# A change to a kernel

A Trainium2 kernel in raw Bass. Each change is traced through the code before it is run; then its result is given, and at the end why.

## The inputs

From the reference program:

~~~python
kernel_name = 'mk_adaln_d1_jaxref_r4_e579e9'
~~~

The reference program's inputs, by name, type and shape:

~~~text
L0_attn_x: float32 [4, 2048, 256]
L0_attn_w_in: float32 [768, 256]
L0_attn_kernel_offsets: float32 [16, 16]
L0_attn_kernel_amplitudes: float32 [16, 16]
L0_attn_kernel_sharpness: float32 [16, 16]
L0_ffn_w_gate: float32 [704, 256]
L0_ffn_w_up: float32 [704, 256]
L0_ffn_w_down: float32 [256, 704]
L0_c: float32 [4, 256]
L0_wmod: float32 [256, 1536]
~~~

## The kernel

This version passes the check below. Parts that the changes do not touch are left out, as marked.

~~~python
import concourse.bass as bass
from concourse import mybir
from contextlib import ExitStack
P = 128
HD = 16
BLOCK = 16
VW = 32
CH = 512
PARTS = 3
Q_PARTS = (0, 0, 1, 1, 0, 2)
K_PARTS = (0, 1, 0, 1, 2, 0)
STACK = len(Q_PARTS) * HD
SHIFT_ROWS = 2
LO_SCALE = 2.0 ** 11
def adaln_block_kernel(nc, x_in, w_in, offs, amps, sharp, w_gate, w_up, w_down, c_in, wmod, out):
    fp32, bf16, fp16, i32 = mybir.dt.float32, mybir.dt.bfloat16, mybir.dt.float16, mybir.dt.int32
    ALU, ACT, AX = mybir.AluOpType, mybir.ActivationFunctionType, mybir.AxisListType
    B, L, D = x_in.shape
    H, KG = offs.shape
    FF = w_gate.shape[0]
    NT = L // P
    NC = L // CH
    TPC = CH // P
# ... lines 24 to 27 left out
    GW = G2 // P
# ... lines 29 to 41 left out
    with ctx:
        def sem(name):
            return ctx.enter_context(nc.semaphore(name))
        def held(stack):
            return lambda name, shape, dt: stack.enter_context(nc.sbuf_tensor(name, shape, dt))
        def psum(stack):
            return lambda name, shape, dt: stack.enter_context(nc.psum_tensor(name, shape, dt))
        START = 2
        ready = lambda i: i + START + 1
        free2 = lambda i: i + START - 1
        free1 = lambda i: i + START
        def chain(eng, done, base):
            count = [0]
            def link(ins):
                count[0] += 1
                ins.then_inc(done, 1)
                eng.wait_ge(done, base + count[0])
                return count[0]
            return link
# ... lines 61 to 66 stand in the diff
        ln_tmp = keep("ln_tmp", [P, 5, T], fp32)
        rstd = keep("rstd", [P, T], fp32)
        nmr = keep("nmr", [P, T], fp32)
        wguT = keep("wguT", [P, FC, 2 * FF], fp32)
        wdT = keep("wdT", [P, FT, D], fp32)
        def ln_statistics(dve, link, s_var, s_sqrt, turn):
# ... lines 73 to 79 left out
            nc.vector.scalar_tensor_tensor(out=var, in0=sq, scalar=0.25, in1=m2,
                                           op0=ALU.mult, op1=ALU.add).then_inc(s_var, 1)
# ... lines 82 to 98 left out
        with ExitStack() as st:
# ... lines 100 to 109 left out
            s_xin = sem("s_xin")
            s_win = sem("s_win")
            s_small = sem("s_small")
            s_consts = sem("s_consts")
            s_pool1 = sem("s_pool1")
            s_dve1 = sem("s_dve1")
            s_silu = sem("s_silu")
            s_rep = sem("s_rep")
            s_modp = sem("s_modp")
            s_modr = sem("s_modr")
            s_grel = sem("s_grel")
            s_gexp = sem("s_gexp")
            s_gout = sem("s_gout")
            s_var = sem("s_var")
# ... lines 124 to 130 stand in the diff
            s_fte = sem("s_fte")
            s_fload = sem("s_fload")
            s_fq = sem("s_fq")
            with ExitStack() as st1:
                sb1, ps1 = held(st1), psum(st1)
                NG = H * KG
                rel_i = sb1("rel_i", [P, GW], i32)
                rel = sb1("rel", [P, GW], fp32)
                par = sb1("par", [P, 3, NG], fp32)
                bump = sb1("bump", [P, NG, GW], fp32)
                bump2 = sb1("bump2", [P, NG, GW], fp32)
# ... lines 142 to 147 stand in the diff
                    @block.sync
                    def _(sp):
                        with sp.Fori(0, B) as b:
                            for q in range(NC):
                                sp.dma_start(X[:, bass.ds(b * NT + q * TPC, TPC), :],
                                             x_in[bass.ds(b, 1), q * CH:(q + 1) * CH, :].rearrange(
                                                 "a (t p) d -> p (a t) d", p=P)).then_inc(s_xin, 16)
                    @block.scalar
                    def _(act):
                        act.dma_start(par[:, 0, :], offs.rearrange("h k -> (h k)").partition_broadcast(P)).then_inc(s_small, 16)
                        act.dma_start(par[:, 1, :], sharp.rearrange("h k -> (h k)").partition_broadcast(P)).then_inc(s_small, 16)
                        act.dma_start(par[:, 2, :], amps.rearrange("h k -> (h k)").partition_broadcast(P)).then_inc(s_small, 16)
                        with nc.allow_non_contiguous_dma(reason="1024 values of c"):
                            for f in range(FC):
                                act.dma_start(c_raw[:, f, :], c_in[:, f * P:(f + 1) * P].rearrange(
                                    "b p -> p b")).then_inc(s_small, 16)
                        act.dma_start(w_raw[:], w_in.rearrange("(t p) d -> p t d", p=P)).then_inc(s_win, 16)
                        act.dma_start(wmod_sb[:], wmod.rearrange("(f p) n -> p f n", p=P)).then_inc(s_win, 16)
                        act.wait_ge(s_small, (3 + FC) * 16)
                        nc.scalar.activation(c_act[:], c_raw[:], ACT.Silu).then_inc(s_silu, 1)
                        for t in range(3 * D // P):
                            act.wait_ge(s_wt, t + 1)
                            nc.scalar.copy(winT[:, :, t * P:(t + 1) * P], pt[t % 2][:, :, 0:P]).then_inc(s_wte, 1)
                        act.wait_ge(s_grel, 1)
                        nc.scalar.activation(bump2[:], bump[:], ACT.Exp).then_inc(s_gexp, 1)
                        act.wait_ge(s_var, 1)
                        nc.scalar.activation(ln_tmp[:, 1, :], ln_tmp[:, 4, :], ACT.Sqrt).then_inc(s_sqrt, 1)
                    @block.gpsimd
                    def _(pool):
                        nc.gpsimd.memset(ident[:], 0.0)
                        nc.gpsimd.memset(revid[:], 0.0)
                        nc.gpsimd.iota(rel_i[:], pattern=[[1, GW]], base=-(L - 1), channel_multiplier=GW).then_inc(s_pool1, 1)
                        pool.wait_ge(s_pool1, 1)
                        nc.gpsimd.affine_select(out=ident[:], in_=ident[:], compare_op=ALU.not_equal, fill=1.0,
                                                base=0, pattern=[[-1, P]], channel_multiplier=1)
                        nc.gpsimd.affine_select(out=revid[:], in_=revid[:], compare_op=ALU.not_equal, fill=1.0,
                                                base=-(P - 1), pattern=[[1, P]], channel_multiplier=1).then_inc(s_consts, 1)
                    @block.vector
                    def _(dve):
                        link = chain(dve, s_dve1, 0)
                        dve.wait_ge(s_silu, 1)
                        nc.vector.tensor_copy(c_rep[:], c_act[:].unsqueeze(3).broadcast_to((P, FC, B, P))).then_inc(s_rep, 1)
# ... lines 190 to 194 left out
                        wide = lambda k: par[:, k, :].unsqueeze(2).broadcast_to((P, NG, GW))
                        link(nc.vector.tensor_tensor(bump[:], wide(0), rel[:].unsqueeze(1).broadcast_to((P, NG, GW)), ALU.subtract))
                        link(nc.vector.tensor_tensor(bump2[:], bump[:], wide(1), ALU.mult))
                        nc.vector.tensor_tensor(bump[:], bump2[:], bump[:], ALU.mult).then_inc(s_grel, 1)
                        dve.wait_ge(s_gexp, 1)
                        link(nc.vector.tensor_tensor(bump[:], bump2[:], wide(2), ALU.mult))
# ... lines 201 to 207 stand in the diff
                                dve.wait_ge(s_modp, k + 1)
                                src, dst = pm[k % 2][:, 0, 0:D], mod_row[:, slot, b, :]
                                if fix == "as is":
                                    nc.vector.tensor_copy(dst, src).then_inc(s_modr, 1)
                                elif fix == "one more":
                                    nc.vector.tensor_scalar_add(dst, src, 1.0).then_inc(s_modr, 1)
                                else:
# ... lines 215 to 221 left out
                                    nc.vector.tensor_tensor(dst, sgn[:, 0:D], dst, ALU.mult).then_inc(s_modr, 1)
                                k += 1
                        for piece in range(2):
                            for f in range(FC):
                                dve.wait_ge(s_modp, k + 1)
                                src, dst = pm[k % 2][:, 0, 0:B], mod_col[:, piece, f, :]
                                nc.vector.tensor_scalar_add(dst, src, float(piece)).then_inc(s_modr, 1)
                                k += 1
                        dve.wait_ge(s_xin, 16 * B * NC)
# ... lines 231 to 235 left out
                        dve.wait_ge(s_modr, 4 * B + 2 * FC + T // 2)
                        ln_statistics(dve, link, s_var, s_sqrt, 1)
                    @block.tensor
                    def _(pe):
# ... lines 240 to 259 left out
                        for piece in range(2):
                            for fo in range(FC):
                                pe.wait_ge(s_modr, k - 1)
                                for f in range(FC):
                                    last = nc.tensor.matmul(pm[k % 2][:, 0, 0:B],
                                                            wmod_sb[:, f, piece * D + fo * P:piece * D + (fo + 1) * P],
                                                            c_act[:, f, :], start=(f == 0), stop=(f == FC - 1))
# ... lines 267 to 278 stand in the diff
                DN = 2 * FT * D
                f_raw = sb1("f_raw", [P, FR], fp32)
                f_q = sb1("f_q", [P, FR], fp32)
                f_xn = sb1("f_xn", [P, FR], fp32)
                f_tmp = sb1("f_tmp", [P, FR], fp32)
                f_max = sb1("f_max", [P, FR // BLOCK], fp32)
# ... lines 285 to 296 left out
                with nc.Block() as block:
                    @block.sync
                    def _(sp):
                        sp.wait_ge(s_fz, 1)
                        for which, w in enumerate((w_gate, w_up)):
                            at = which * FT * D
                            full = FT - 1 if FTAIL < P else FT
                            sp.dma_start(f_raw[:, at:at + full * D].rearrange("p (t d) -> p t d", d=D),
                                         w[0:full * P, :].rearrange("(t p) d -> p t d", p=P)).then_inc(s_fload, 16)
                            if FTAIL < P:
                                sp.dma_start(f_raw[0:FTAIL, at + full * D:at + FT * D], w[full * P:FF, :]).then_inc(s_fload, 16)
                        sp.dma_start(f_raw[:, DN:].rearrange("p (t d) -> p t d", d=FF),
                                     w_down.rearrange("(t p) d -> p t d", p=P)).then_inc(s_fload, 16)
                    @block.vector
                    def _(dve):
                        link = chain(dve, s_fdve, 0)
                        nc.vector.memset(f_raw[:], 0.0).then_inc(s_fz, 1)
                        dve.wait_ge(s_fload, 16 * (5 if FTAIL < P else 3))
                        quantise(link, f_raw[:], f_q[:], f_max[:], f_inv[:], f_xn[:], f_tmp[:])
                        dve.sem_inc(s_fq, 1)
                    @block.tensor
                    def _(pe):
                        pe.wait_ge(s_fq, 1)
                        for k, job in enumerate(jobs):
                            if k >= 2:
                                pe.wait_ge(s_fte, k - 1)
                            for f, (src, rows, cols, dst) in enumerate(job):
                                last = nc.tensor.transpose(pf[k % 2][0:cols, f, 0:rows], src, ident[0:rows, 0:rows])
                            last.then_inc(s_ft, 1)
                    @block.scalar
                    def _(act):
                        for k, job in enumerate(jobs):
                            act.wait_ge(s_ft, k + 1)
                            for f, (src, rows, cols, dst) in enumerate(job):
                                last = nc.scalar.copy(dst, pf[k % 2][0:cols, f, 0:rows])
                            last.then_inc(s_fte, 1)
            with ExitStack() as st1:
                sb1, ps1 = held(st1), psum(st1)
# ... lines 335 to 343 left out
                s_hn, s_tp, s_hT, s_v, s_vsb = (sem(n) for n in ("s_hn", "s_tp", "s_hT", "s_v", "s_vsb"))
                s_qk, s_hi, s_rest, s_mid, s_lo = (sem(n) for n in ("s_qk", "s_hi", "s_rest", "s_mid", "s_lo"))
                s_part = [sem(f"s_part{i}") for i in range(2)]
                s_vst = [sem(f"s_vst{i}") for i in range(2)]
                with nc.Block() as block:
                    @block.vector
                    def _(dve):
                        dve.sem_inc(s_rest, START)
                        with dve.Fori(0, B) as b:
                            for q in range(NC):
                                g, u = b * NC + q, q % 2
                                dve.wait_ge(s_tp, free2(g))
# ... lines 356 to 361 left out
                                for m in range(NU):
                                    i = g * NU + m
                                    dve.wait_ge(s_hi, i + 1)
                                    nc.vector.scalar_tensor_tensor(
                                        out=rest[:, m % 2, :], in0=pqk[m % 2][:, :], scalar=(HD ** -0.5 if m < FC else 1.0),
                                        in1=part[:, m % 2, 0, :], op0=ALU.mult, op1=ALU.subtract).then_inc(s_rest, 1)
# ... lines 368 to 371 left out
                    def _(pe):
                        pe.sem_inc(s_tp, START)
                        pe.sem_inc(s_v, START)
                        with pe.Fori(0, B) as b:
                            for q in range(NC):
                                g, u = b * NC + q, q % 2
                                pe.wait_ge(s_hn, g + 1)
                                pe.wait_ge(s_hT, free1(g))
# ... lines 380 to 386 left out
                                pe.wait_ge(s_hT, ready(g))
                                for m in range(NU):
                                    is_k = m >= FC
                                    col = (0 if is_k else 2 * D) + (m % FC) * P
                                    pe.wait_ge(s_rest, free2(g * NU + m))
# ... lines 392 to 395 left out
                                pe.wait_ge(s_vsb, free1(g))
# ... lines 397 to 402 left out
                    def _(act):
# ... lines 404 to 408 left out
                        with act.Fori(0, B) as b:
                            for q in range(NC):
                                g, u = b * NC + q, q % 2
                                act.wait_ge(s_tp, ready(g))
                                act.wait_ge(s_v, free2(g))
# ... lines 414 to 419 left out
                                for m in range(NU):
# ... lines 421 to 423 left out
                                    nc.scalar.mul(part[:, m % 2, 0, :], pqk[m % 2][:, :],
                                                  HD ** -0.5 if m < FC else 1.0).then_inc(s_hi, 1)
                                    act.wait_ge(s_rest, ready(i))
                                    nc.scalar.copy(part[:, m % 2, 1, :], rest[:, m % 2, :]).then_inc(s_mid, 1)
                                act.wait_ge(s_v, ready(g))
# ... lines 429 to 431 left out
                    def _(sp):
                        with sp.Fori(0, B) as b:
                            for q in range(NC):
                                g, u = b * NC + q, q % 2
                                rq = NC - 1 - q
                                for m in range(NU):
                                    scr, at = (q_scr, q) if m < FC else (k_scr, rq)
                                    sp.wait_ge(s_lo, g * NU + m + 1)
                                    f = m % FC
                                    sp.dma_start(scr[bass.ds(b, 1), :, f * P:(f + 1) * P, at * CH:(at + 1) * CH].rearrange(
                                        "a s p c -> p (a s) c"), part[:, m % 2, :, :]).then_inc(s_part[m % 2], 16)
                                sp.wait_ge(s_vsb, ready(g))
                                sp.dma_start(v_scr[bass.ds(b, 1), rq * TPC:(rq + 1) * TPC, :, :].rearrange(
                                    "a t p d -> p (a t) d"), vsb[:, u, :, :]).then_inc(s_vst[u], 16)
                        for i in range(2):
                            sp.wait_ge(s_part[i], 16 * (B * NC * (NU // 2) + 1))
                            sp.wait_ge(s_vst[i], 16 * (B * NC // 2 + 1))
        LEAD = 2
        QUAD = 4
# ... lines 451 to 456 stand in the diff
            max_tab = sb("max_tab", [P, TW], fp16)
            q_st = sb("q_st", [P, 2, L], bf16)
            k_st = sb("k_st", [P, 2, L], bf16)
            v_st = sb("v_st", [P, 2, NT, VW], fp32)
            probs = sb("probs", [P, 2 * QUAD, CH], fp32)
            accT = sb("accT", [P, 2, CH], fp32)
            half_out = sb("half_out", [P, 2, HW], bf16)
            half_max = sb("half_max", [P, 2, TPC, 2], fp32)
# ... lines 465 to 501 stand in the diff
                    pool.wait_ge(s_setup, 1)
                    nc.gpsimd.memset(v_st[:, :, :, HD:HD + 1], 1.0).then_inc(s_setup, 1)
                    pool.wait_ge(s_setup, 2)
                    nc.gpsimd.memset(k_st[STACK:STACK + SHIFT_ROWS, :, :], 1.0)
            with nc.Block() as block:
                @block.sync
                def _(sp):
                    def load_tables(h):
                        for part_no in range(2):
                            sp.dma_start(bias_tab[:, h % 2, part_no, :] if isinstance(h, int) else
                                         bias_tab[:, bass.ds(h % 2, 1), part_no, :].rearrange("p a y -> p (a y)"),
                                         bass.AP(g_scr, (part_no * H + h) * G2, [[1, P], [1, TW]])).then_inc(s_tab, 16)
                    def load_item(h, b, u):
                        for scr, rows, order in ((q_scr, q_st, Q_PARTS), (k_scr, k_st, K_PARTS)):
                            for blk, pt_no in enumerate(order):
                                sp.dma_start(rows[blk * HD:(blk + 1) * HD, u, :],
                                             scr[b, pt_no, bass.ds(h * HD, HD), :]).then_inc(s_stack[u], 16)
                        sp.dma_start(v_st[:, u, :, 0:HD], v_scr[b, :, :, bass.ds(h * HD, HD)].rearrange(
                            "t p d -> p t d")).then_inc(s_stack[u], 16)
                    def store_shift(i, pr, u, c):
                        sp.wait_ge(s_shT, ready(i))
                        for r in range(SHIFT_ROWS):
                            sp.dma_start(q_st[STACK + r:STACK + r + 1, u, c * CH:(c + 1) * CH].rearrange(
                                "a (t p) -> a t p", p=P), shiftT[r * TPC:(r + 1) * TPC, pr, :]).then_inc(s_shrow[pr], 16)
                    def head(h, last):
                        for b in range(B):
# ... lines 528 to 532 left out
                            if not (last and b + 2 >= B):
                                sp.wait_ge(s_log, ready((h * B + b + 1) * NC * NT - 1))
                                sp.wait_ge(s_pv, ready((h * B + b + 1) * NC * NQ - 1))
# ... lines 536 to 539 left out
                    for pr in range(2):
                        sp.sem_inc(s_shrow[pr], 16 * SHIFT_ROWS)
# ... lines 542 to 549 left out
                def _(pe):
                    def max_tile(i, u, c, k):
                        rows = q_st[0:STACK, u, c * CH + k * P:c * CH + (k + 1) * P]
                        for hf in range(2):
                            n = (i * TPC + k) * 2 + hf
                            pe.wait_ge(s_ttr, free2(n))
                            for x in range(HB):
                                at = hf * HW + x * CH
                                last = nc.tensor.matmul(p_max[:, hf, x * CH:(x + 1) * CH], rows,
                                                        k_st[0:STACK, u, at:at + CH], start=True, stop=True)
                            last.then_inc(s_mx, 1)
                    def max_loads(turn, u):
                        pe.wait_ge(s_stack[u], 16 * LOADS * (turn + 1))
# ... lines 563 to 584 stand in the diff
                        if j == 0:
                            pe.wait_ge(s_acc, free1(i))
                        for g in range(QUAD):
                            kt = j * QUAD + g
# ... lines 589 to 599 stand in the diff
                            n = np_ * 2 + u
                            hs = (np_ // (B // 2)) % 2
                            for c in range(NC):
                                i = n * NC + c
                                begins = kind == "first" and u == 0 and c == 0
                                more = kind != "last" or u * NC + c < 2 * NC - LEAD
                                follows = kind != "last" or u * NC + c < 2 * NC - 1
# ... lines 607 to 614 stand in the diff
                                        values_quad(i - 1, u if c else 1 - u, NQ - 1)
                                    if j == 1:
# ... lines 617 to 623 stand in the diff
                                        for k in range(j * TPQ, (j + 1) * TPQ):
                                            max_tile(i + LEAD, mu, mc, k)
                    for s in (s_mx, s_shp, s_log, s_pv, s_po):
                        pe.sem_inc(s, START)
                    max_loads(0, 0)
                    for k in range(TPC):
                        max_tile(0, 0, 0, k)
                    shift_rows(0, 0, True)
                    for k in range(TPC):
                        max_tile(1, 0, 1, k)
                    pair(0, "first")
                    with pe.Fori(1, N // 2 - 1) as np_:
# ... lines 636 to 642 stand in the diff
                        act.wait_ge(s_pv, free2(i * NQ + j))
                        for kt in range(j * QUAD, (j + 1) * QUAD):
                            act.wait_ge(s_log, ready(i * NT + kt))
# ... lines 646 to 652 stand in the diff
                            for c in range(NC):
                                i = (np_ * 2 + u) * NC + c
                                begins = kind == "first" and u == 0 and c == 0
                                for j in range(NQ):
                                    exp_quad(i, j)
# ... lines 658 to 667 left out
                def _(dve):
                    def row_tiles(i, pr, c, ks):
                        for k in ks:
                            for hf in range(2):
                                n = (i * TPC + k) * 2 + hf
                                at = c * CH + k * P + hf * HW
                                dve.wait_ge(s_mx, ready(n))
                                dve.wait_ge(s_ttr, free2(n))
                                dve.sem_inc(s_turn, 1)
                                nc.vector.tensor_tensor_reduce(
                                    out=half_out[:, hf, :], in0=p_max[:, hf, :], in1=max_tab[:, at:at + HW], scale=1.0,
                                    scalar=-3.0e38, op0=ALU.add, op1=ALU.max,
                                    accum_out=half_max[:, pr, k, hf:hf + 1]).then_inc(s_ttr, 1)
                    def shift_parts(i, pr, base):
                        link = chain(dve, s_adve, base)
                        dve.wait_ge(s_ttr, ready((i + 1) * TPC * 2 - 1))
                        link(nc.vector.tensor_tensor(row_max[:, pr, :], half_max[:, pr, :, 0], half_max[:, pr, :, 1], ALU.max))
                        dve.wait_ge(s_shp, free2(i))
                        link(nc.vector.tensor_single_scalar(shift[:, pr, 0, :], row_max[:, pr, :], -1.0, ALU.mult))
                        nc.vector.scalar_tensor_tensor(out=shift[:, pr, 1, :], in0=row_max[:, pr, :], scalar=-1.0,
                                                       in1=shift[:, pr, 0, :], op0=ALU.mult, op1=ALU.subtract).then_inc(s_sh, 1)
                    def copy_shift(i, pr, turn):
# ... lines 690 to 702 stand in the diff
                        src = bias_tab[:, h % 2, 0, :] if isinstance(h, int) else bias_tab[:, bass.ds(h % 2, 1), 0, :].rearrange("p a y -> p (a y)")
                        nc.vector.tensor_copy(max_tab[:, :], src).then_inc(s_maxtab, 1)
                    def pair(np_, kind):
                        for u in range(2):
                            n = np_ * 2 + u
                            for c in range(NC):
                                i = n * NC + c
                                begins = kind == "first" and u == 0 and c == 0
                                more = kind != "last" or u * NC + c < 2 * NC - LEAD
                                follows = kind != "last" or u * NC + c < 2 * NC - 1
                                mc, ahead = (c + LEAD) % NC, (c + LEAD) // NC
                                if more and mc == 0:
                                    table(i + LEAD, (n + ahead) // B)
                                    dve.wait_ge(s_maxtab, n + ahead + 1)
                                for j in range(NQ):
# ... lines 718 to 724 stand in the diff
                                    shift_parts(i + LEAD, c % 2, 2 * (i + LEAD))
                    for s in (s_ttr, s_sh, s_on, s_shT):
                        dve.sem_inc(s, START)
                    table(0, 0)
                    dve.wait_ge(s_maxtab, 1)
                    for i in range(LEAD):
                        row_tiles(i, i % 2, i, range(TPC))
                        shift_parts(i, i % 2, 2 * i)
                        if i == 0:
                            copy_shift(0, 0, 0)
                    pair(0, "first")
# ... lines 736 to 742 stand in the diff
                    with pool.Fori(0, H) as h:
# ... lines 744 to 750 stand in the diff
                                rows = X[:, bass.ds(b * NT + c * TPC, TPC), bass.ds(h * HD, HD)]
                                nc.gpsimd.tensor_tensor(rows, rows, o_g[:, pr, :, :], ALU.add).then_inc(s_xup, 1)
        with ExitStack() as st:
            sb, ps = held(st), psum(st)
            h0 = sb("h0", [P, 2, D], fp32)
# ... lines 756 to 780 left out
            (s_h0, s_h1, s_h2, s_xq, s_xt, s_xqT, s_gu, s_gs, s_hh, s_hq, s_ht, s_hqT,
             s_dn, s_fo, s_fg, s_res, s_fdv, s_bns, s_var2, s_sqrt2, s_adv, s_bdv) = (sem(n) for n in names)
            s_out = [sem(f"s_out{i}") for i in range(2)]
            row = lambda ap: ap.rearrange("p a d -> p (a d)")
            with nc.Block() as block:
                @block.vector
                def _(dve):
                    with dve.Fori(0, T // 2) as t2:
                        for u in range(2):
                            last = nc.vector.bn_stats(row(ln_stat[:, bass.ds(t2 * 2 + u, 1), :]), row(X[:, bass.ds(t2 * 2 + u, 1), :]))
                        last.then_inc(s_bns, 1)
                    dve.wait_ge(s_bns, T // 2)
                    ln_statistics(dve, chain(dve, s_fdv, 0), s_var2, s_sqrt2, 1)
                @block.scalar
                def _(act):
                    act.wait_ge(s_var2, 1)
                    nc.scalar.activation(ln_tmp[:, 1, :], ln_tmp[:, 4, :], ACT.Sqrt).then_inc(s_sqrt2, 1)
# ... lines 798 to 806 left out
            with nc.Block() as block:
                @block.scalar
                def _(act):
                    def turn(t, u, has):
                        if has(2):
                            act.wait_ge(s_h1, free2(t + 2))
                            nc.scalar.activation(h0[:, u, :], row(X[:, bass.ds(t + 2, 1), :]), ACT.Identity,
                                                 bias=nmr[:, bass.ds(t + 2, 1)], scale=rstd[:, bass.ds(t + 2, 1)]).then_inc(s_h0, 1)
                        if has(0):
                            act.wait_ge(s_gu, ready(t))
                            act.wait_ge(s_hh, free2(t))
                            nc.scalar.activation(gs[:, u], p_gu[:, 0:2, 0:HALF], ACT.Silu).then_inc(s_gs, 1)
                        if has(1):
                            act.wait_ge(s_xt, ready(t + 1))
                            act.wait_ge(s_gu, free2(t + 1))
                            nc.scalar.copy(xqT[:, 1 - u], p_xt[:, 0:D].rearrange("p (f c) -> p f c", f=FC)).then_inc(s_xqT, 1)
                        if has(-1):
                            v = 1 - u
                            act.wait_ge(s_ht, ready(t - 1))
                            act.wait_ge(s_dn, free2(t - 1))
# ... lines 827 to 830 left out
                            act.wait_ge(s_dn, ready(t - 1))
                            act.wait_ge(s_fg, free2(t - 1))
# ... lines 833 to 837 left out
                def _(pool):
                    def turn(t, u, has):
                        if has(2):
                            b = (t + 2) // NT
                            pool.wait_ge(s_h0, ready(t + 2))
                            nc.gpsimd.tensor_tensor(h1[:, u, :], h0[:, u, :], row(mod_row[:, CB, bass.ds(b, 1), :]), ALU.mult).then_inc(s_h1, 1)
                            pool.wait_ge(s_h1, ready(t + 2))
                            pool.wait_ge(s_xq, free2(t + 2))
                            nc.gpsimd.tensor_tensor(h2[:, u, :], h1[:, u, :], row(mod_row[:, SB, bass.ds(b, 1), :]), ALU.add).then_inc(s_h2, 1)
                        if has(-1):
                            v, b = 1 - u, (t - 1) // NT
                            pool.wait_ge(s_fo, ready(t - 1))
                            nc.gpsimd.tensor_tensor(fg[:, v, :], fo[:, v, :], row(mod_row[:, GB, bass.ds(b, 1), :]), ALU.mult).then_inc(s_fg, 1)
                            pool.wait_ge(s_fg, ready(t - 1))
                            pool.wait_ge(s_out[v], 16 * ((t - 1) // 2 + 1))
                            nc.gpsimd.tensor_tensor(res[:, v, :], fg[:, v, :], row(X[:, bass.ds(t - 1, 1), :]), ALU.add).then_inc(s_res, 1)
                    for s in (s_h1, s_h2, s_fg, s_res):
                        pool.sem_inc(s, START)
                    for v in range(2):
                        pool.sem_inc(s_out[v], 16)
                    tiles(pool, turn)
                @block.vector
                def _(dve):
# ... lines 861 to 881 left out
                def _(pe):
# ... lines 883 to 917 left out
                def _(sp):
                    with sp.Fori(0, B) as b:
                        for k in range(NT):
                            sp.wait_ge(s_res, ready(b * NT + k))
                            sp.dma_start(out[bass.ds(b, 1), k * P:(k + 1) * P, :].rearrange("a p d -> (a p) d"),
                                         res[:, k % 2, :]).then_inc(s_out[k % 2], 16)
                    for v in range(2):
                        sp.wait_ge(s_out[v], 16 * (T // 2 + 1))
# ... lines 926 to 943 left out
~~~

## The check

Each version is built for the chip and then run in the instruction-level simulator with its race detector on. The run must end, and the outputs must be finite and agree with the reference within bounds. A version can fail by a data race, a semaphore race, a deadlock, NaN or inf, wrong values, a read of memory that it has not written, or a refusal by the build. The simulator fills memory that was never written with NaN and refuses most reads of bytes that still belong to an earlier tile.

## Change 1, to the kernel above

~~~diff
--- before.py
+++ after.py
@@ -61,6 +61,7 @@
         keep = held(ctx)
         X = keep("X", [P, T, D], fp32)
         ident = keep("ident", [P, P], fp32)
+        live = keep("live", [1, H * NC], i32)
         mod_row = keep("mod_row", [P, 4, B, D], fp32)
         GA, SB, CB, GB = range(4)
         ln_stat = keep("ln_stat", [P, T, 6], fp32)
@@ -124,7 +125,7 @@
             s_sqrt = sem("s_sqrt")
             s_wt = sem("s_wt")
             s_wte = sem("s_wte")
-            s_gst = sem("s_gst")
+            s_gst, s_gmt, s_gmd, s_gm = (sem(n) for n in ("s_gst", "s_gmt", "s_gmd", "s_gm"))
             s_fz = sem("s_fz")
             s_fdve = sem("s_fdve")
             s_ft = sem("s_ft")
@@ -142,6 +143,12 @@
                 gval = sb1("gval", [P, H, GW], fp32)
                 glo = sb1("glo", [P, H, GW], fp32)
                 gpart = sb1("gpart", [P, 2, H, GW], fp16)
+                g_abs = sb1("g_abs", [P, H], fp32)
+                g_row = sb1("g_row", [H, P], fp32)
+                g_win = sb1("g_win", [H, NC, NT], fp32)
+                g_bit = sb1("g_bit", [H, NT], fp32)
+                g_word = sb1("g_word", [H, NC], fp32)
+                g_live = sb1("g_live", [H, NC], i32)
                 pm = [ps1(f"pm{i}", [P, 2, CH], fp32) for i in range(2)]
                 pt = [ps1(f"pt{i}", [P, 2, CH], fp32) for i in range(2)]
                 with nc.Block() as block:
@@ -201,7 +208,9 @@
                         link(nc.vector.tensor_reduce(gval[:], bump[:].rearrange("p (h k) w -> p h w k", k=KG), AX.X, ALU.add))
                         link(nc.vector.tensor_copy(gpart[:, 0], gval[:]))
                         link(nc.vector.tensor_tensor(glo[:], gval[:], gpart[:, 0], ALU.subtract))
-                        nc.vector.tensor_single_scalar(gpart[:, 1], glo[:], LO_SCALE, ALU.mult).then_inc(s_gout, 1)
+                        link(nc.vector.tensor_single_scalar(gpart[:, 1], glo[:], LO_SCALE, ALU.mult))
+                        nc.vector.tensor_reduce(g_abs[:], gpart[:].rearrange("p a h w -> p h a w"), AX.XY, ALU.max,
+                                                apply_absolute_value=True).then_inc(s_gout, 1)
                         k = 0
                         for b in range(B):
                             for slot, (piece, fix) in enumerate(((2, "gain"), (3, "as is"), (4, "one more"), (5, "gain"))):
@@ -267,12 +276,32 @@
                                 last.then_inc(s_modp, 1)
                                 k += 1
                 with nc.Block() as block:
+                    @block.tensor
+                    def _(pe):
+                        nc.tensor.transpose(pt[0][0:H, 0, 0:P], g_abs[:], ident[:]).then_inc(s_gmt, 1)
+                    @block.vector
+                    def _(dve):
+                        link = chain(dve, s_gmd, 0)
+                        for kt in range(NT):
+                            nc.vector.memset(g_bit[:, kt:kt + 1], float(2 ** kt))
+                        dve.wait_ge(s_gmt, 1)
+                        link(nc.vector.tensor_copy(g_row[:], pt[0][0:H, 0, 0:P]))
+                        for c in range(NC):
+                            window = bass.AP(g_row, c * CH // GW, [[P, H], [P // GW, NT], [1, (P + CH) // GW]])
+                            last = nc.vector.tensor_reduce(g_win[:, c, :], window, AX.X, ALU.max)
+                        link(last)
+                        link(nc.vector.tensor_single_scalar(g_win[:], g_win[:], 0.0, ALU.is_gt))
+                        link(nc.vector.tensor_tensor(g_win[:], g_win[:], g_bit[:].unsqueeze(1).broadcast_to((H, NC, NT)), ALU.mult))
+                        link(nc.vector.tensor_reduce(g_word[:], g_win[:], AX.X, ALU.add))
+                        nc.vector.tensor_copy(g_live[:], g_word[:]).then_inc(s_gm, 1)
+                with nc.Block() as block:
                     @block.sync
                     def _(sp):
                         for part in range(2):
                             sp.dma_start(g_scr[part].rearrange("h (p w) -> p h w", w=GW),
                                          gpart[:, part]).then_inc(s_gst, 16)
-                        sp.wait_ge(s_gst, 32)
+                        sp.dma_start(live[:].rearrange("a (h c) -> a h c", c=NC), g_live[:]).then_inc(s_gst, 16)
+                        sp.wait_ge(s_gst, 48)
             with ExitStack() as st1:
                 sb1, ps1 = held(st1), psum(st1)
                 FR = 2 * FT * D + FC * FF
@@ -451,6 +480,7 @@
         NQ = NT // QUAD
         TPQ = TPC // NQ if TPC >= NQ else 1
         STEPS = N * NC
+        OT = TPC // 2
         with ExitStack() as st:
             sb, ps = held(st), psum(st)
             bias_tab = sb("bias_tab", [P, 2, 2, TW], fp16)
@@ -465,37 +495,33 @@
             row_max = sb("row_max", [P, 2, TPC], fp32)
             shift = sb("shift", [P, 2, SHIFT_ROWS, TPC], bf16)
             shiftT = sb("shiftT", [SHIFT_ROWS * TPC, 2, P], bf16)
-            den = sb("den", [P, 2, TPC], fp32)
+            den = sb("den", [P, 2, OT], fp32)
+            o_sum = sb("o_sum", [P, 2, OT, HD + 1], fp32)
             o_n = sb("o_n", [P, 2, TPC, HD], fp32)
             o_g = sb("o_g", [P, 2, TPC, HD], fp32)
             ident_bf = sb("ident_bf", [P, P], bf16)
             ident16 = sb("ident16", [P, 2, P], fp16)
-            fold = sb("fold", [P, VW], fp32)
             p_max = ps("p_max", [P, 2, HW], fp32)
             p_log = [ps(f"p_log{i}", [P, CH], fp32) for i in range(2)]
             p_acc = ps("p_acc", [P, CH], fp32)
             p_misc = ps("p_misc", [P, CH], fp32)
-            p_out = p_misc[:, 0:TPC * VW].rearrange("p (t w) -> p t w", w=VW)
+            p_out = p_misc[:, 0:OT * P].rearrange("p (t g w) -> p t g w", g=QUAD, w=VW)
             p_sh = p_misc[0:SHIFT_ROWS * TPC, CH // 2:CH // 2 + P // 2].bitcast(bf16)
-            s_setup, s_setdve = sem("s_setup"), sem("s_setdve")
+            s_setup = sem("s_setup")
             s_tab = sem("s_tab")
             s_stack = [sem(f"s_stack{i}") for i in range(2)]
             s_mx, s_ttr, s_sh, s_shp, s_shT = (sem(n) for n in ("s_mx", "s_ttr", "s_sh", "s_shp", "s_shT"))
             s_shrow = [sem(f"s_shrow{i}") for i in range(2)]
-            s_adve, s_den, s_maxtab, s_turn = sem("s_adve"), sem("s_den"), sem("s_maxtab"), sem("s_turn")
+            s_adve, s_den, s_maxtab, s_turn, s_norm = (sem(n) for n in ("s_adve", "s_den", "s_maxtab", "s_turn", "s_norm"))
             s_log, s_exp, s_pv, s_acc, s_po, s_on, s_xg, s_xup = (
                 sem(n) for n in ("s_log", "s_exp", "s_pv", "s_acc", "s_po", "s_on", "s_xg", "s_xup"))
             LOADS = len(Q_PARTS) + len(K_PARTS) + 1
             with nc.Block() as block:
                 @block.vector
                 def _(dve):
-                    link = chain(dve, s_setdve, 0)
                     nc.vector.tensor_copy(ident_bf[:], ident[:])
                     nc.vector.tensor_copy(ident16[:, 0], ident[:])
                     nc.vector.tensor_single_scalar(ident16[:, 1], ident[:], 1.0 / LO_SCALE, ALU.mult)
-                    link(nc.vector.tensor_tensor(fold[:], ident[:, 0:VW], ident[:, VW:2 * VW], ALU.add))
-                    link(nc.vector.tensor_tensor(fold[:], fold[:], ident[:, 2 * VW:3 * VW], ALU.add))
-                    link(nc.vector.tensor_tensor(fold[:], fold[:], ident[:, 3 * VW:4 * VW], ALU.add))
                 @block.gpsimd
                 def _(pool):
                     nc.gpsimd.memset(v_st[:, :, :, HD:], 0.0).then_inc(s_setup, 1)
@@ -563,22 +589,26 @@
                     def shift_rows(i, pr, begins):
                         pe.wait_ge(s_sh, ready(i))
                         if not begins:
-                            pe.wait_ge(s_on, free1(i - 2))
+                            pe.wait_ge(s_on, ready(2 * (i - 2) - 1))
                         pe.wait_ge(s_shT, free1(i))
                         nc.tensor.transpose(p_sh, shift[:, pr, :, :].rearrange(
                             "p r t -> p (r t)"), ident_bf[:]).then_inc(s_shp, 1)
-                    def logits_quad(i, u, c, j, hs):
+                    def logits_quad(i, u, c, j, hs, word):
                         for kt in range(j * QUAD, (j + 1) * QUAD):
                             n = i * NT + kt
                             bank = p_log[kt % 2][:, :]
+                            keys = k_st[0:STACK + SHIFT_ROWS, u, kt * P:(kt + 1) * P]
+                            queries = q_st[0:STACK + SHIFT_ROWS, u, c * CH:(c + 1) * CH]
+                            y = kt * P + c * CH
                             pe.wait_ge(s_exp, free2(n))
-                            nc.tensor.matmul(bank, k_st[0:STACK + SHIFT_ROWS, u, kt * P:(kt + 1) * P],
-                                             q_st[0:STACK + SHIFT_ROWS, u, c * CH:(c + 1) * CH], start=True, stop=False)
-                            y = kt * P + c * CH
-                            for part_no in range(2):
-                                tab = bias_tab[:, bass.ds(hs, 1), part_no, y:y + CH].rearrange("p a y -> p (a y)")
-                                last = nc.tensor.matmul(bank, ident16[:, part_no], tab, start=False, stop=part_no == 1)
-                            last.then_inc(s_log, 1)
+                            with pe.If((word >> kt) & 1):
+                                nc.tensor.matmul(bank, keys, queries, start=True, stop=False)
+                                for part_no in range(2):
+                                    tab = bias_tab[:, bass.ds(hs, 1), part_no, y:y + CH].rearrange("p a y -> p (a y)")
+                                    last = nc.tensor.matmul(bank, ident16[:, part_no], tab, start=False, stop=part_no == 1)
+                                last.then_inc(s_log, 1)
+                            with pe.Else():
+                                nc.tensor.matmul(bank, keys, queries, start=True, stop=True).then_inc(s_log, 1)
                     def values_quad(i, u, j):
                         n = i * NQ + j
                         pe.wait_ge(s_exp, ready(n * QUAD + QUAD - 1))
@@ -589,11 +619,12 @@
                             last = nc.tensor.matmul(p_acc[g * VW:(g + 1) * VW, :], v_st[:, u, kt, :], probs[:, kt % (2 * QUAD), :],
                                                     start=(j == 0), stop=(j == NQ - 1), tile_position=(0, g * VW))
                         last.then_inc(s_pv, 1)
-                    def out_rows(i, pr):
+                    def out_rows(i, pr, r):
                         pe.wait_ge(s_acc, ready(i))
-                        pe.wait_ge(s_on, free1(i))
-                        for k in range(TPC):
-                            last = nc.tensor.matmul(p_out[:, k, :], accT[:, pr, k * P:(k + 1) * P], fold[:], start=True, stop=True)
+                        pe.wait_ge(s_on, free1(2 * i + r))
+                        for k in range(OT):
+                            t = r * OT + k
+                            last = nc.tensor.transpose(p_misc[:, k * P:(k + 1) * P], accT[:, pr, t * P:(t + 1) * P], ident[:])
                         last.then_inc(s_po, 1)
                     def pair(np_, kind):
                         for u in range(2):
@@ -607,8 +638,9 @@
                                 mc, ahead = (c + LEAD) % NC, (c + LEAD) // NC
                                 mu = (u + ahead) % 2
                                 pe.wait_ge(s_shrow[c % 2], 16 * SHIFT_ROWS * (n * (NC // 2) + c // 2 + 2))
+                                word = pe.value_load(live[0:1, bass.ds((np_ // (B // 2)) * NC + c, 1)], min_val=0, max_val=2 ** NT - 1)
                                 for j in range(NQ):
-                                    logits_quad(i, u, c, j, hs)
+                                    logits_quad(i, u, c, j, hs, word)
                                     if j > 0:
                                         values_quad(i, u, j - 1)
                                     elif not begins:
@@ -617,7 +649,11 @@
                                         if follows:
                                             shift_rows(i + 1, (c + 1) % 2, begins)
                                         if not begins:
-                                            out_rows(i - 1, (c + 1) % 2)
+                                            out_rows(i - 1, (c + 1) % 2, 0)
+                                    if j == 2 and not begins:
+                                        if follows:
+                                            pe.wait_ge(s_shT, ready(i + 1))
+                                        out_rows(i - 1, (c + 1) % 2, 1)
                                     if more:
                                         if j == 0 and mc == 0:
                                             max_loads(np_ + (u + ahead) // 2, mu)
@@ -636,7 +672,8 @@
                         pair(np_, "middle")
                     pair(N // 2 - 1, "last")
                     values_quad(STEPS - 1, 1, NQ - 1)
-                    out_rows(STEPS - 1, (NC - 1) % 2)
+                    for r in range(2):
+                        out_rows(STEPS - 1, (NC - 1) % 2, r)
                 @block.scalar
                 def _(act):
                     def exp_quad(i, j):
@@ -646,7 +683,7 @@
                             nc.scalar.activation(probs[:, kt % (2 * QUAD), :], p_log[kt % 2][:, :], ACT.Exp).then_inc(s_exp, 1)
                     def copy_acc(i, pr):
                         act.wait_ge(s_pv, ready(i * NQ + NQ - 1))
-                        act.wait_ge(s_po, free2(i))
+                        act.wait_ge(s_po, free2(2 * i - 1))
                         nc.scalar.copy(accT[:, pr, :], p_acc[:, :]).then_inc(s_acc, 1)
                     def pair(np_, kind):
                         for u in range(2):
@@ -690,13 +727,18 @@
                         dve.wait_ge(s_shp, ready(i))
                         dve.wait_ge(s_shrow[pr], 16 * SHIFT_ROWS * (turn + 1))
                         nc.vector.tensor_copy(shiftT[:, pr, :], p_sh).then_inc(s_shT, 1)
-                    def normalise(i, pr):
-                        dve.wait_ge(s_po, ready(i))
-                        dve.wait_ge(s_xup, free2(i))
-                        nc.vector.reciprocal(den[:, pr, :], p_out[:, :, HD]).then_inc(s_den, 1)
-                        dve.wait_ge(s_den, i + 1)
-                        nc.vector.tensor_tensor(o_n[:, pr, :, :], p_out[:, :, 0:HD],
-                                                den[:, pr, :].unsqueeze(2).broadcast_to((P, TPC, HD)), ALU.mult).then_inc(s_on, 1)
+                    def normalise(i, pr, r):
+                        n = 2 * i + r
+                        dve.wait_ge(s_po, ready(n))
+                        if r == 0:
+                            dve.wait_ge(s_xup, free2(i))
+                        nc.vector.tensor_reduce(o_sum[:, r], p_out[:, :, :, 0:HD + 1].rearrange("p t g w -> p t w g"),
+                                                AX.X, ALU.add).then_inc(s_on, 1)
+                        dve.wait_ge(s_on, ready(n))
+                        nc.vector.reciprocal(den[:, r, :], o_sum[:, r, :, HD]).then_inc(s_den, 1)
+                        dve.wait_ge(s_den, n + 1)
+                        nc.vector.tensor_tensor(o_n[:, pr, r * OT:(r + 1) * OT, :], o_sum[:, r, :, 0:HD],
+                                                den[:, r, :].unsqueeze(2).broadcast_to((P, OT, HD)), ALU.mult).then_inc(s_norm, 1)
                     def table(i, h):
                         dve.wait_ge(s_tab, 32 * (h + 1))
                         dve.wait_ge(s_ttr, i * TPC * 2 + START)
@@ -718,7 +760,9 @@
                                     if more:
                                         row_tiles(i + LEAD, c % 2, mc, range(j * TPQ, (j + 1) * TPQ))
                                     if j == 1 and not begins:
-                                        normalise(i - 1, (c + 1) % 2)
+                                        normalise(i - 1, (c + 1) % 2, 0)
+                                    if j == 2 and not begins:
+                                        normalise(i - 1, (c + 1) % 2, 1)
                                     if j == 1 and follows:
                                         copy_shift(i + 1, (c + 1) % 2, n * (NC // 2) + (c + 1) // 2)
                                 if more:
@@ -736,7 +780,8 @@
                     with dve.Fori(1, N // 2 - 1) as np_:
                         pair(np_, "middle")
                     pair(N // 2 - 1, "last")
-                    normalise(STEPS - 1, (NC - 1) % 2)
+                    for r in range(2):
+                        normalise(STEPS - 1, (NC - 1) % 2, r)
                 @block.gpsimd
                 def _(pool):
                     pool.sem_inc(s_xup, START)
@@ -744,7 +789,7 @@
                         with pool.Fori(0, B) as b:
                             for c in range(NC):
                                 i, pr = (h * B + b) * NC + c, c % 2
-                                pool.wait_ge(s_on, ready(i))
+                                pool.wait_ge(s_norm, 2 * (i + 1))
                                 gate = mod_row[:, GA, bass.ds(b, 1), bass.ds(h * HD, HD)].broadcast_to((P, TPC, HD))
                                 nc.gpsimd.tensor_tensor(o_g[:, pr, :, :], o_n[:, pr, :, :], gate, ALU.mult).then_inc(s_xg, 1)
                                 pool.wait_ge(s_xg, i + 1)
~~~

### Trace

**1. The hunks in order.**
- `live` [1, H*NC] i32, kept for the whole kernel.
- New semaphores `s_gmt`, `s_gmd`, `s_gm`.
- New tiles `g_abs`, `g_row`, `g_win`, `g_bit`, `g_word`, `g_live`.
- The `gpart[:, 1]` write is linked; `s_gout` moves to a reduce into `g_abs`.
- New block: PE transposes `g_abs` into `pt[0]`; DVE builds one bit word per (h, c).
- DMA `g_live` to `live`; the `s_gst` wait goes 32 to 48.
- `OT = TPC // 2`; `den` shrinks, `o_sum` is new, `fold` and `s_setdve` go, `s_norm` is new, `p_out` is [P, OT, QUAD, VW].
- `shift_rows` waits on a new `s_on` count; `logits_quad` branches on `word`.
- `out_rows` and `normalise` run twice per step (r = 0, 1); `s_po` and `s_on` count twice.
- `value_load` from `live`; new PE wait `s_shT >= ready(i + 1)` at j == 2.
- `copy_acc` waits `free2(2 * i - 1)`; Pool waits on `s_norm`.

**2. Shapes.** TPC = 512/128 = 4 and OT = 2. `p_out` covers columns 0:256 of `p_misc`. `p_sh` covers 256:320. They are disjoint columns of one 2 KiB bank. The Trainium skill, page "PSUM — Partial Sum Buffer", states that two engines on one bank and quadrant collide even on disjoint columns. Every PE write and DVE read of `p_misc` therefore needs ordering. L, NT and NQ are set in left-out lines; inside `pair`, r = 1 is reached only if NQ >= 3.

**3. First new block, the `g_bit` writes.** The DVE stream is:
- `nc.vector.memset(g_bit[:, kt:kt + 1], ...)` for NT columns, with no `then_inc`;
- `dve.wait_ge(s_gmt, 1)`;
- linked copy to `g_row` (`s_gmd` = 1), linked last reduce (2), linked `is_gt` (3);
- the multiply that reads `g_bit`.

Is `g_bit` read stale? The wait for `s_gmd >= 1` follows an instruction queued after the memsets. The same page states that the VectorE queue is strict FIFO. Three completed, waited instructions lie between the writes and the read, so this closes. The NC reduces write disjoint `g_win[:, c, :]`, and `link(last)` covers them in the same way.

**4. Cross-block reads.** `g_abs` is written in the previous block, and the PE transpose carries no wait. `g_live` raises `s_gm`, and the SP DMA in the next block has no wait on it. Both rest on the block boundary. The diff shows the `gpart` store in its own block with no printed wait on `s_gout`, and `ident_bf` crosses blocks likewise. The author also opened a separate block for each step. What the boundary does is not printed, so this is an assumption that lowers the chance. The increments sit on the writing instructions themselves, so each write has a completion signal.

**5. The window.** Partition p of `gval` holds table positions p*GW to (p+1)*GW-1. For tile (kt, c) the bias table reads positions kt*P + c*CH + p + y, a span of P + CH - 1 = 639. The window starts at column (c*CH + kt*P)/GW and runs (P+CH)/GW columns. G2 is left out. With G2 = 2L, the last end is (L-CH + L-P + 640)/GW = 2L/GW = 128, exactly the row length. Dim 0 steps P, one row of `g_row`. A clear bit means both fp16 parts are zero over the window, so the skipped matmuls would add 0. The sum of powers of two stays exact in fp32 for NT <= 24.

**6. The `live` DMA.** The destination view is [1, H, NC] on partition 0 and the source is [H, NC]. Both hold H*NC i32 elements in the same order. No later dim steps a partition. `store_shift` has the same form. Three DMAs raise 3 × 16 = 48, matching the wait. All of `live` is written before `value_load`, whose index head*NC + c is at most H*NC - 1. Both branches raise `s_log` once, on a matmul.

**7. New counts.** After `out_rows` n = 2i + r, `s_po` = n + 3 = ready(n). After the reduce n, `s_on` = ready(n). `out_rows` waits `s_on >= n + 2`, which is reduce n-1 complete; n = 0 needs 2, given by START. `normalise` n waits `s_po >= ready(n)`.

**8. PE writes against DVE reads of `p_misc`, step i.**
- `shift_rows(i+1)` waits `ready(2(i-1) - 1)` = ready(2i-3), the reduce (i-2, 1), the last one issued before. For i = 1 the value is 2, met at once. It also waits `s_shT >= i + 3` = ready(i), so `copy_shift(i)` is done.
- `out_rows(i-1, 0)` follows those waits. The DVE reduce (i-1, 0) waits on `s_po`; PE writes finish in program order, so the `p_sh` write is complete too.
- `copy_shift(i+1)` follows that reduce, so it runs after both PE writes. At i = 0 it waits on `s_shp` and no `out_rows` runs.
- `out_rows(i-1, 1)` waits for `copy_shift(i+1)` through `s_shT` and for reduce (i-1, 0) through `s_on`.
- Last step, `follows` false: `copy_shift(STEPS-1)` was waited on at j == 2 of the step before. The final two `out_rows` alternate with their reduces.

No pair is left open.

**9. SBUF reuse.**
- `copy_acc(i)` overwrites the slot read by `out_rows(i-2, r)`, last n = 2i-3, which needs 2i. The wait is free2(2i-1) = 2i: it matches. For i = 0 it is 0 and for i = 1 it is 2; the ACT preset of `s_po` is PE's START.
- `o_sum[:, r]` is rewritten at n+2. Its reader, multiply n, is followed by reduce n+1 and reciprocal n+1, both waited on by DVE. FIFO order closes this, and `den[:, r]` likewise.
- `o_n[:, pr]` is guarded by the `s_xup` wait at r = 0, which precedes r = 1 on the same queue.
- Pool waits `s_norm >= 2(i+1)`, both halves, with no preset.

**10. Deadlock.** PE at j == 2 needs `copy_shift(i+1)`. That needs `s_shp` and `s_po`, both raised at PE j == 1. It also needs the DVE `row_tiles` for j <= 1, fed by `max_tile` calls at PE j <= 1, which precede the wait. `normalise(i-1, 1)` follows `row_tiles` j = 2, whose `max_tile` follows `out_rows` r = 1. `max_tile` waits only on `s_ttr` two back. The chain has no cycle.

**11. Values.** The transpose of `accT` gives columns g*VW + w. The reduce over g of w = 0..16 equals the old `fold` sum, with the denominator at w = HD. All 128 partitions of `p_acc` are written. The fp32 transposes write fp32 PSUM and accumulate nothing. The waits removed with `fold` ordered only `fold`. SBUF growth is small.

**12. Weighing.** No printed line gives a fault. What stays open is builder acceptance of `value_load` on PE, the shift in `pe.If`, the register use over many branches, and the block-boundary ordering of step 4. The riskiest new access is `out_rows(i-1, ..., 1)` writing the `p_misc` bank beside `copy_shift`, closed by `pe.wait_ge(s_shT, ready(i + 1))`. The forecast is a pass.

Verdict before the run: it passes the check (chance of passing: 66 in 100).

### Result

The version passed the check.

## Why change 1 passed

A near version failed with a data race:

~~~text
PsumBankConflict: PSUM bank conflict (core 0): PE WRITE(p_misc) and the earlier DVE READ(p_misc) both use PSUM bank 7, partitions 0-31, and nothing orders them: the earlier instruction is DVE instruction #447 and engine PE is only synchronized with DVE instructions through #444.
Prior Instruction I-19839 : DVE TensorCopy wait:S[s_shrow0]>=64 out=[dt.bfloat16@shiftT_set:[[256, 8], [1, 128]]] in=[dt.bfloat16@p_misc_set+512:[[1024, 8], [1, 128]]]  update:S[s_shT]++1
[cut]
~~~

From that version to this one:

~~~diff
--- before.py
+++ after.py
@@ -651,7 +651,7 @@
                                         if not begins:
                                             out_rows(i - 1, (c + 1) % 2, 0)
-                                            if NQ < 3:
-                                                out_rows(i - 1, (c + 1) % 2, 1)
                                     if j == 2 and not begins:
+                                        if follows:
+                                            pe.wait_ge(s_shT, ready(i + 1))
                                         out_rows(i - 1, (c + 1) % 2, 1)
                                     if more:
@@ -762,6 +762,4 @@
                                     if j == 1 and not begins:
                                         normalise(i - 1, (c + 1) % 2, 0)
-                                        if NQ < 3:
-                                            normalise(i - 1, (c + 1) % 2, 1)
                                     if j == 2 and not begins:
                                         normalise(i - 1, (c + 1) % 2, 1)
~~~

The weakest place is `p_misc`. It is [P, CH] fp32, 512 values per partition, one 2 KiB bank. The `out_rows` transposes write columns 0:256, and `p_sh` holds columns 256:320. The Trainium skill, page "PSUM — Partial Sum Buffer", states that two engines on one bank and quadrant collide even on disjoint columns; the message applies the same rule.

Before the change, `out_rows` ran once, at j == 1. `copy_shift` stood on DVE behind `normalise` and its `s_po` wait, and the next PE write, in `shift_rows`, waited on `s_shT`.

The change adds a second PE write at j == 2, `out_rows(i - 1, (c + 1) % 2, 1)`. Its wait `s_on >= free1(2 * i + r)` covers the r = 0 reduce only. DVE then runs the reciprocal, the multiply and `copy_shift(i + 1)`, which reads `p_sh`. `pe.wait_ge(s_shT, ready(i + 1))` holds PE until that copy completes.

The near version lacks this wait. Its message names I-19839, a copy from `p_misc` into `shiftT` that raises `s_shT`, DVE #447, with PE synchronized through #444. Reduce, reciprocal, multiply and copy fit #444 to #447. The PE instruction is cut; it is likely the first r = 1 transpose. A run on the chip: not run.

The trace in hindsight. Step 8 decided it, and step 12 named the right line. Step 9 has one false phrase: "the ACT preset of `s_po` is PE's START". ACT presets nothing there; PE alone does `sem_inc(s, START)` on `s_po`. The counts beside it, 0 and 2, hold.

Step 2 is also wrong that L, NT and NQ are set in left-out lines: `B, L, D = x_in.shape`, `NT = L // P` and `NQ = NT // QUAD` are printed.

Steps 2, 4 and 5 rested on unprinted values or assumptions: NQ >= 3, block-boundary ordering, G2 = 2L. Step 9's `o_sum` and `den` reuse rested on queue order. The pass settles these for the simulator, along with the builder's acceptance of `value_load` and `pe.If`; it settles nothing about the chip.

To carry over. When a change adds a PE write to a PSUM bank that also holds a second region, list every DVE or ACT read of the whole bank between that write's waits and the next one, not only the reads of the columns written. Here the semaphore of the write's own consumer stopped short of the later `p_sh` copy, which needed its own wait.
